# A change to a kernel

A Trainium2 kernel in raw Bass. Each change is traced through the code before it is run; then its result is given, and at the end why.

## The inputs

From the reference program:

~~~python
kernel_name = 'mk_decoder_preln_d2_seqx_r8_58d4a9'
~~~

The reference program's inputs, by name, type and shape:

~~~text
x: float32 [4, 512, 128]
ctx_1024: float32 [4, 32, 128]
fside_BxSxS2_0: float32 [4, 512, 32]
mask_Bx1xS2_ik0: int32 [4, 1, 32]
mask_BxSxS2_ik1: int32 [4, 512, 32]
L0_attn_w_qkv: float32 [128, 384]
L0_attn_wo: float32 [128, 128]
L0_attn_lambda_q1: float32 [8]
L0_attn_lambda_q2: float32 [8]
L0_attn_lambda_k1: float32 [8]
L0_attn_lambda_k2: float32 [8]
L0_attn_norm_w: float32 [16, 8]
L0_ffn_gate_w: float32 [8, 128]
L0_ffn_gate_up_proj: float32 [8, 128, 256]
L0_ffn_down_proj: float32 [8, 128, 128]
L1_attn_Wq: float32 [128, 1024]
L1_attn_Wk: float32 [128, 256]
L1_attn_Wv: float32 [128, 256]
L1_attn_Wo: float32 [1024, 128]
L1_xattn_wq_k: float32 [128, 128]
L1_xattn_wq_b: float32 [128]
L1_xattn_wk_k: float32 [128, 128]
L1_xattn_wk_b: float32 [128]
L1_xattn_wv_k: float32 [128, 128]
L1_xattn_wv_b: float32 [128]
L1_xattn_wo_k: float32 [128, 128]
L1_xattn_wo_b: float32 [128]
L1_ffn_wg_red: float32 [16, 128]
L1_ffn_wg: float32 [8, 16]
L1_ffn_w1: float32 [8, 128, 512]
L1_ffn_b1: float32 [8, 512]
L1_ffn_w2: float32 [8, 512, 128]
L1_ffn_b2: float32 [8, 128]
~~~

## The kernel

This version passes the check below. Parts that the changes do not touch are left out, as marked.

~~~python
from contextlib import ExitStack
import concourse.bass as bass
from concourse import mybir
F32 = mybir.dt.float32
BF16 = mybir.dt.bfloat16
I32 = mybir.dt.int32
ALU = mybir.AluOpType
ACT = mybir.ActivationFunctionType
AX_X = mybir.AxisListType.X
P = 128
B, S, D = 4, 512, 128
SB = S // P
NT = B * SB
KEYS = 32
E = 8
# ... lines 16 to 23 left out
def wait(eng, sem, value):
    if isinstance(value, int) and value <= 0:
        return
    eng.wait_ge(sem, value)
# ... lines 28 to 32 left out
class Scope:
# ... lines 34 to 40 left out
    def sb(self, name, shape, dt=F32):
        return self.ctx.enter_context(self.nc.sbuf_tensor(f"{self.prefix}_{name}", shape, dt))
    def ps(self, name, shape, dt=F32):
        return self.ctx.enter_context(self.nc.psum_tensor(f"{self.prefix}_{name}", shape, dt))
    def sem(self, name):
        self.sems.append(self.nc.alloc_semaphore(f"{self.prefix}_{name}"))
        return self.sems[-1]
    def block(self):
        return self.ctx.enter_context(self.nc.Block())
class Chain:
    def __init__(self, eng, sem):
        self.eng, self.sem, self.n = eng, sem, 0
    def __call__(self, ins):
        self.n += 1
        ins.then_inc(self.sem, 1)
        self.eng.wait_ge(self.sem, self.n)
class LayerNorm:
    EPS = 1e-5
    def __init__(self, sc, g, psum, rows=None, tag="ln"):
        self.g, self.psum = g, psum
        self.rows = g.XN if rows is None else rows
        self.stats = sc.sb(tag + "_stats", [P, NT, 6])
        self.mv = sc.sb(tag + "_mv", [P, NT, 2])
        self.ve = sc.sb(tag + "_ve", [P, NT])
        self.rstd = sc.sb(tag + "_rstd", [P, NT])
# ... lines 66 to 71 stand in the diff
                x_ready(dve, b)
            for n in range(SB * b, SB * b + SB):
                dve.bn_stats(self.stats[:, n, :], self.g.X[:, n, :]).then_inc(self.stat, 1)
            for n in range(SB * b, SB * b + SB):
                dve.wait_ge(self.stat, n + 1)
                dve.bn_aggr(self.mv[:, n, :], self.stats[:, n, :]).then_inc(self.aggr, 1)
    def gpsimd(self, pool, batches=range(B)):
        for b in batches:
            t = slice(SB * b, SB * b + SB)
            pool.wait_ge(self.aggr, SB * (b + 1))
            pool.tensor_scalar(self.ve[:, t], self.mv[:, t, 1], self.EPS, None, ALU.add).then_inc(self.eps, 1)
            pool.wait_ge(self.eps, b + 1)
            pool.tensor_tensor(self.rstd[:, t], self.ve[:, t], self.g.mhalf[:, 0:SB], ALU.pow).then_inc(self.rstd_s, 1)
    def vector_norm(self, dve, batches=range(B)):
        for b in batches:
            dve.wait_ge(self.rstd_s, b + 1)
# ... lines 88 to 93 stand in the diff
            wait(pe, self.xt, b + 1 - len(self.psum))
            for t in range(SB):
                last = pe.transpose(self.psum[b % len(self.psum)][:, t * P:(t + 1) * P], self.rows[:, SB * b + t, 0:D],
                                    self.g.ident[:, :])
            last.then_inc(self.turned, 1)
    def scalar(self, act, batches=range(B)):
        for b in batches:
            act.wait_ge(self.turned, b + 1)
            act.activation(self.g.XT[:, b * S:(b + 1) * S], self.psum[b % len(self.psum)][:, :], ACT.Copy
                           ).then_inc(self.xt, 1)
    def vector_copy(self, dve, b):
        dve.wait_ge(self.turned, b + 1)
        dve.tensor_copy(self.g.XT[:, b * S:(b + 1) * S], self.psum[b % len(self.psum)][:, :]).then_inc(self.xt, 1)
    def ready(self, eng, b):
        eng.wait_ge(self.xt, b + 1)
FH = 512
FC = FH // P
# ... lines 111 to 127 left out
def stage_project0(nc, g, dram, out):
    with ExitStack() as ctx:
        sc = Scope(nc, ctx, "p0")
        bank = [sc.ps(f"bank{i}", [P, 512]) for i in range(2)]
        ln = LayerNorm(sc, g, [sc.ps(f"ln{i}", [P, 512]) for i in range(2)])
# ... lines 133 to 137 left out
        x_in = [sc.sem(f"x_in{b}") for b in range(B)]
        w_in, const, tok0, tok1, qkv, s_hi, s_v, s_rest, s_mid, s_lo = (
            sc.sem(n) for n in ("w_in", "const", "q_padded", "k_padded", "qkv", "hi_done", "v_done", "rest_done", "mid_done",
# ... lines 141 to 143 left out
        small_in, s_small, s_smallc = sc.sem("small_in"), sc.sem("small_turned"), sc.sem("small_copied")
        placed = {n: sc.sem("placed_" + n) for n in ("pool", "act", "act_hi", "dve")}
        block = sc.block()
        def placements(n, which, part):
            buf = {"hi": hi, "mid": mid, "lo": lo}[part]
            tok, slots, col = {"q": (g.q_tok, Q_SLOTS, 0), "k": (g.k_tok, K_SLOTS, D)}[which]
            units = slice(QUADS * (n // SB), QUADS * (n // SB) + QUADS)
# ... lines 151 to 158 left out
        def _(sp):
            for b in range(B):
                sp.dma_start(g.X[:, SB * b:SB * b + SB, :],
# ... lines 162 to 197 left out
        def _(dve):
# ... lines 199 to 202 left out
            ln.vector_norm(dve)
# ... lines 204 to 220 left out
        def _(pe):
# ... lines 222 to 224 left out
            for n in range(NT):
                ln.ready(pe, n // SB)
# ... lines 227 to 229 left out
                pe.matmul(bank[n % 2][:, 0:3 * D], g.XT[:, n * P:(n + 1) * P], wqkv[:, :],
# ... lines 231 to 262 left out
def stage_attention0(nc, g):
    with ExitStack() as ctx:
        sc = Scope(nc, ctx, "a0")
        rows = [sc.ps(f"rows{i}", [P, 2, S]) for i in range(2)]
        turned = [sc.ps(f"turned{i}", [P, S]) for i in range(3)]
        acc = sc.ps("acc", [P, S])
        rows16 = [r[:, 0, :].bitcast(BF16) for r in rows]
# ... lines 270 to 293 left out
        quarter = [rows[0][:, 0, :], rows[0][:, 1, :], rows[1][:, 0, :], rows[1][:, 1, :]]
# ... lines 295 to 297 left out
        ln = LayerNorm(sc, g, own)
        ln2 = LayerNorm(sc, g, own, tag="ln2")
        diag = sc.sb("diag", [P, B, SB, D])
        mask = sc.sb("mask", [P, B, KEYS], I32)
        bias = sc.sb("bias", [P, B, KEYS])
# ... lines 303 to 306 left out
        (lastc, last_ms, last_rt, last_done, nw_in, nws, used, laid, zero, diag_in, mask_in, s_bias, s_y, s_res, s_lg, s_l1, s_nm, s_z, s_e, s_sum, s_r, s_w, s_wt,
         s_o, s_x) = (sc.sem(n) for n in (
            "last_chain", "last_squares", "last_root", "last_placed", "nw_in", "nw_scaled", "o_used", "laid_out", "diag_zero", "diag_in", "mask_in", "bias", "projected", "residual", "logits",
            "biased", "max", "shifted", "exp", "sum", "cross_recip", "w_turned", "w_copied", "cross_out", "cross_residual"))
# ... lines 311 to 314 left out
        (row_in, row_out, turn_in, turn_out, cut, nm, pv, os_, rl, vgs, comb, pc, vzero, lam_in, lam) = (
            sc.sem(n) for n in (
# ... lines 317 to 342 left out
        def turn_items(i):
            items = []
            for k in range(16):
                items += [("out", 0)] if k == 9 and has_out(i) else []
                items += [("shift", 0)] if k == 15 and has_row(i) else []
# ... lines 348 to 374 left out
        def _(pe):
# ... lines 376 to 386 left out
            def row_pair(at, what, i, r):
# ... lines 388 to 392 left out
                for jj in range(2):
                    j = (p % 2) * 2 + jj
                    q = slice(32 * j, 32 * j + 32)
                    last = pe.matmul(rows[n % 2][:, jj, :], qk[i % 3][q, 0, sb * P:(sb + 1) * P], qk[i % 3][q, 1, :],
# ... lines 397 to 406 left out
            def turn_tile(i, r, k):
                n = turn_item(i, ("exp", k))
                if k == 0:
                    pe.wait_ge(turn_out, turn_item(i - 1, ("shift", 0)) + 1 + TURNS0 * r)
                wait(pe, turn_out, n - 2 + TURNS0 * r)
                tb, j = k // 4, (k + 2) % 4
                q = slice(32 * j, 32 * j + 32)
# ... lines 414 to 423 left out
            def shift_turn(i, r):
                n = turn_item(i, ("shift", 0))
# ... lines 426 to 449 left out
            def logits_of(b):
                ln.ready(pe, b)
                for t in range(SB):
                    n = SB * b + t
                    last = pe.matmul(own[b][:, t * KEYS:(t + 1) * KEYS], g.XT[:, n * P:(n + 1) * P],
# ... lines 455 to 467 left out
            def rows_turn2(b):
                pe.wait_ge(s_l1, b + 1)
                ln2.tensor(pe, (b,))
# ... lines 471 to 523 left out
        def _(dve):
# ... lines 525 to 532 left out
            def pair_max(i, n, r, p):
                dve.wait_ge(row_in, n + 1 + ROWS * r)
                dve.tensor_reduce(nmax[i % 2][:, p // 2, (p % 2) * 2:(p % 2) * 2 + 2], rows[n % 2][:, :, :], AX_X,
# ... lines 536 to 552 left out
            def residual(b):
                dve.wait_ge(s_y, b + 1)
                x = g.X[:, SB * b:SB * b + SB, :]
# ... lines 556 to 558 left out
            def soften(b):
                dve.wait_ge(s_lg, b + 1)
                dve.wait_ge(s_bias, 1)
                dve.scalar_tensor_tensor(out=cw[:, b], in0=own[b][:, 0:SB * KEYS].rearrange("p (t k) -> p t k", k=KEYS),
                                         scalar=float(D) ** -0.5, in1=spread(bias[:, b, :], 1, SB), op0=ALU.mult,
                                         op1=ALU.add).then_inc(s_l1, 1)
                dve.wait_ge(s_l1, b + 1)
# ... lines 566 to 573 left out
            def cross_add(b):
                dve.wait_ge(s_o, b + 1)
                dve.wait_ge(s_r, b + 1)
                for t in range(SB):
                    x = g.X[:, SB * b + t, :]
# ... lines 579 to 581 left out
            def stats2(b):
                dve.wait_ge(s_x, b + 1)
                ln2.vector_stats(dve, None, (b,))
            def before_last():
                residual(0)
                residual(1)
                ln.vector_norm(dve, (0,))
                residual(2)
                ln.vector_norm(dve, (1,))
                ln.vector_copy(dve, 0)
                ln.vector_norm(dve, (2,))
# ... lines 593 to 623 left out
            ln.vector_norm(dve, (3,))
# ... lines 625 to 634 left out
            ln2.vector_norm(dve, (0,))
            cross_add(3)
            stats2(3)
            ln2.vector_norm(dve, (1, 2, 3))
        @block.scalar
        def _(act):
# ... lines 641 to 645 left out
            def body(i, r):
                if has_out(i) and not has_turn(i):
                    copy_acc(i, r)
                for what, k in turn_items(i):
# ... lines 650 to 653 left out
                    if what == "exp":
# ... lines 655 to 657 left out
                        act.activation(probs[:, (tb % 2) * 4 + j, :], turned[n % 3][:, :], ACT.Exp,
                                       scale=float(HD0) ** -0.5).then_inc(turn_out, 1)
# ... lines 660 to 684 left out
            ln2.scalar(act)
        @block.gpsimd
        def _(pool):
# ... lines 688 to 700 left out
            def body(i, r):
# ... lines 702 to 737 left out
                if i == 1:
# ... lines 739 to 743 left out
                    pool.tensor_scalar(bias[:, :, :], mask[:, :, :], -1e9, None, ALU.mult).then_inc(s_bias, 1)
# ... lines 745 to 777 left out
            ln2.gpsimd(pool)
class Router:
    def __init__(self, sc, g):
# ... lines 781 to 783 left out
        self.pick = [sc.sb(f"rt_pick{i}", [P, NT, E]) for i in range(2)]
# ... lines 785 to 787 left out
        self.logit_s, self.shifted, self.exp, self.chain, self.done = (
            sc.sem(n) for n in ("rt_logits", "rt_shifted", "rt_exp", "rt_chain", "rt_done"))
    def scalar(self, act):
        act.wait_ge(self.shifted, 1)
        act.activation(self.p[:, :, :], self.p[:, :, :], ACT.Exp).then_inc(self.exp, 1)
    def softmax(self, dve, link, logits):
        dve.wait_ge(self.logit_s, 1)
        link(dve.tensor_reduce(self.v[:, :], logits, AX_X, ALU.max, negate=True))
        dve.tensor_tensor(self.p[:, :, :], logits, spread(self.v[:, :], 2, E), ALU.add).then_inc(self.shifted, 1)
# ... lines 797 to 800 left out
    def first_largest(self, dve, link, p, score, pick):
# ... lines 802 to 805 left out
        link(dve.tensor_tensor(pick[:, :, :], self.t[:, :, :], spread(self.v[:, :], 2, E), ALU.is_equal))
    def top2(self, dve, logits, eps):
        link = Chain(dve, self.chain)
        self.softmax(dve, link, logits)
        one, two = self.pick
# ... lines 811 to 816 left out
        for last in (False, True):
# ... lines 818 to 824 left out
    def top1(self, dve, logits):
        link = Chain(dve, self.chain)
        self.softmax(dve, link, logits)
        self.first_largest(dve, link, self.p[:, :, :], self.score, self.pick[0])
        dve.tensor_tensor(self.route[:, :, :].rearrange("p e n -> p n e"), self.pick[0][:, :, :],
                          spread(self.score[:, :], 2, E), ALU.mult).then_inc(self.done, 1)
def stage_mixture0(nc, g):
    with ExitStack() as ctx:
        sc = Scope(nc, ctx, "m0")
        route_ps = sc.ps("route_logits", [P, 512])
# ... lines 835 to 844 left out
        s_gu, s_silu, s_h, s_dn, s_x = (sc.sem(n) for n in ("gate_up", "silu", "hidden", "down", "residual"))
        small_in, blank_s, blank_d, hm = (sc.sem(n) for n in ("small_in", "blank_set", "slots_blank", "constants"))
# ... lines 847 to 864 left out
        def _(pe):
            def route_logits():
                for n in range(NT):
                    last = pe.matmul(route_ps[:, n * E:(n + 1) * E], g.XT[:, n * P:(n + 1) * P], g.gwt[:, :],
                                     start=True, stop=True)
                last.then_inc(rt.logit_s, 1)
# ... lines 871 to 878 left out
            def body(r, first):
                for u in range(2 * B):
# ... lines 881 to 886 left out
                    for half, dst in ((0, gate[k]), (1, up[k])):
                        last = pe.matmul(dst[:, :], wgu[u // B][:, half * D:(half + 1) * D],
                                         g.XT[:, b * S:(b + 1) * S], start=True, stop=True)
                    last.then_inc(s_gu, 1)
                    if first and u == 0:
                        route_logits()
# ... lines 893 to 908 left out
        def _(dve):
            def add(t, e, u):
                dve.wait_ge(s_dn, t + 1)
                for i in range(SB):
                    n = SB * (u % B) + i
                    x = g.X[:, n, :]
# ... lines 915 to 980 left out
def stage_attention1(nc, g):
    with ExitStack() as ctx:
        sc = Scope(nc, ctx, "a1")
# ... lines 984 to 987 left out
        ln = LayerNorm(sc, g, turn)
        LAG, RING = 3, 4
# ... lines 990 to 1004 left out
        w_q_in = [sc.sem(f"wq_in{i}") for i in range(2)]
        copied = [sc.sem(f"turn_copied{j}") for j in range(2)]
        (wv_in, wo_in, cz, v_mm, v_ev, vcp, pj, pje, s_s, mx, ex, ri, scl, tps, pvs, cte, ys, ye) = (
            sc.sem(n) for n in (
# ... lines 1009 to 1072 left out
        def _(pe):
            ln.tensor(pe)
            pe.wait_ge(wv_in, 16)
            for n in range(NT):
                ln.ready(pe, n // SB)
                wait(pe, v_ev, n - 3)
                pe.matmul(score[n // 2 % 2][:, n % 2, 0:HKV * HD1], g.XT[:, n * P:(n + 1) * P], wv[:, :],
# ... lines 1080 to 1082 left out
            def project(i, r, which):
# ... lines 1084 to 1088 left out
                x = g.XT[:, b * S:(b + 1) * S] if isinstance(b, int) else g.XT[:, bass.ds(b * S, S)]
                pe.matmul(misc[:, :], w, x, start=True, stop=True).then_inc(pj, 1)
            def scores_of(i, r, it):
# ... lines 1092 to 1096 left out
                for j in range(2):
                    h = slice(HD1 * j, HD1 * j + HD1)
# ... lines 1099 to 1165 left out
        def _(act):
# ... lines 1167 to 1172 left out
            def copy_projection(i, r, which):
                act.wait_ge(pj, 3 * i + which + 1 + 6 * r)
                if which == 0:
                    act.activation(k_s[i % 2][:, :], misc[:, :], ACT.Copy, scale=float(HD1) ** -0.5).then_inc(pje, 1)
# ... lines 1177 to 1180 left out
            def exp_of(i, r, it):
                t, width = ITEMS * i + it, (BLOCKS[it % SB] + 1) * P
                act.wait_ge(mx, t + 1 + 2 * ITEMS * r)
                wait(act, tps, 2 * (t - RING + 1) + 4 * ITEMS * r)
                for j in range(2):
                    act.activation(prob[t % RING][:, j, 0:width], score[t % 2][:, j, 0:width], ACT.Exp,
                                   bias=nmax[:, t % RING, j:j + 1], accum_out=rsum[:, t % RING, j:j + 1]).then_inc(ex, 1)
# ... lines 1188 to 1198 left out
            def body(i, r):
                for it in range(ITEMS):
# ... lines 1201 to 1205 left out
                    if has_unit(i):
                        exp_of(i, r, it)
# ... lines 1208 to 1219 left out
        def _(dve):
            ln.vector_stats(dve)
            ln.vector_norm(dve)
# ... lines 1223 to 1238 left out
            def body(i, r):
                for it in range(ITEMS):
# ... lines 1241 to 1250 left out
                    if it == 5 and has_last(i):
                        b = batch_of(i - 1, r)
                        dve.wait_ge(ys, i + 2 * r)
                        x = (g.X[:, SB * b:SB * b + SB, :] if isinstance(b, int) else
                             g.X[:, bass.ds(b * SB, SB), :])
# ... lines 1256 to 1264 left out
def stage_cross1_mixture1(nc, g, out):
    with ExitStack() as ctx:
        sc = Scope(nc, ctx, "c1")
        proj = sc.ps("proj", [P, S])
# ... lines 1269 to 1272 left out
        ln = LayerNorm(sc, g, [proj, proj])
        hmask = sc.sb("hmask", [P, H2])
        bias = sc.sb("bias", [P, NT, KEYS])
        ctx4 = sc.sb("ctx4", [P, B, 4, KEYS])
        kt = sc.sb("kt", [P, B, KEYS])
        kd = sc.sb("kd", [P, B, H2, KEYS])
        vd = sc.sb("vd", [P, B, G2, W2])
        qt = sc.sb("qt", [P, B, S])
        w = [sc.sb(f"w{i}", [P, H2, KEYS]) for i in range(3)]
        wg = [sc.sb(f"wg{i}", [P, H2, KEYS]) for i in range(2)]
        wt = [sc.sb(f"wt{i}", [P, G2, P]) for i in range(2)]
        nmax = sc.sb("nmax", [P, 3, H2])
        rsum = sc.sb("rsum", [P, 2, SB, H2])
        on = [sc.sb(f"on{i}", [P, SB, D]) for i in range(2)]
        ot = [sc.sb(f"ot{i}", [P, S]) for i in range(2)]
        (hm, vz, s_bias, c4, s_kt, s_ktc, s_kd, s_v, s_vd, s_q, s_qc, s_lg, s_l1, s_nm, s_z, s_e, s_sum,
         s_r, s_w, s_wt, s_wtc, s_o, s_on, s_ot, s_otc, s_y, s_x, s_xb) = (sc.sem(n) for n in (
            "head_mask", "v_zeroed", "bias", "ctx4", "k_projected", "k_copied", "k_placed",
            "v_projected", "v_placed", "q_projected", "q_copied", "logits", "biased", "max", "shifted", "exp", "sum",
            "recip", "gated", "w_turned", "w_copied", "out", "out_normed", "out_turned", "out_copied", "y",
            "residual", "bias_added"))
# ... lines 1294 to 1302 stand in the diff
        route_t, bias_ps = flat[5], [proj[:, :], flat[0]]
        wge = sc.sb("wge", [P, E])
        wsq = sc.sb("wsq", [E, GD])
        wnorm = sc.sb("wnorm", [E, 4])
        wgu = sc.sb("wgu", [E, GD])
        wgut = sc.sb("wgut", [GD, E])
        b1t = sc.sb("b1t", [P, E, FC])
        rp = sc.sb("rp", [P, NT, E])
        rv = sc.sb("rv", [P, NT])
        rtop = sc.sb("rtop", [P, NT, E])
        pick16 = sc.sb("pick16", [P, NT, E], BF16)
        rts = sc.sb("rts", [P, NT, E])
        rtt = sc.sb("rtt", [P, P])
        ones8 = sc.sb("ones8", [P, E])
        tiles_i = sc.sb("tiles_i", [P, E], I32)
        tiles = sc.sb("tiles", [P, E])
# ... lines 1319 to 1340 left out
        xs_in = [sc.sem(f"xs_in{t}") for t in range(TILES1)]
        back = [sc.sem(f"back{b}") for b in range(B)]
        y_out = [sc.sem(f"y_out{i}") for i in range(4)]
        (prep, wn, wnd, prep_c, r_logit, r_shift, r_exp, s_pick, s_rank, chain, s_pos, s_rts, s_rtt, s_rttc, s_bo, s_bx,
         s_map, s_b1, scat, s_id, s_xp, s_xc, s_w1, s_up, s_h, s_dn, s_ys, s_fin, stored) = (sc.sem(n) for n in (
             "prepared", "norm_pool", "norm", "prep_copied", "route_logits", "route_shifted", "route_exp", "picked",
# ... lines 1347 to 1352 left out
        def width(p): return PASSES[p][1] - PASSES[p][0]
        def span(p): return slice(*PASSES[p])
        STATS, NORM, TURN, PROJ = {1: 2, 5: 3}, {2: 2, 6: 3}, {0: 1, 3: 2, 7: 3}, {1: 1, 4: 2, 8: 3}
# ... lines 1356 to 1359 left out
        def _(sp):
# ... lines 1361 to 1370 left out
            for b in range(B):
                sp.wait_ge(s_fin, b + 1)
                sp.dma_start(out[b].rearrange("(t p) d -> p t d", p=P), g.X[:, SB * b:SB * b + SB, :]).then_inc(stored, 16)
            sp.wait_ge(stored, 16 * B)
        @block.gpsimd
        def _(pool):
# ... lines 1377 to 1382 left out
                               pattern=[[HD2, H2]], channel_multiplier=-1).then_inc(hm, 1)
            pool.memset(vd[:, :, :, :], 0.0).then_inc(vz, 1)
            pool.wait_ge(g.c1_in, 16 * C1_LOADS)
            pool.tensor_scalar(bias[:, :, :], g.c1_mask[:, :, :], -1.0, 1e9, ALU.add, ALU.mult).then_inc(s_bias, 1)
            ln.gpsimd(pool, (0, 1))
            for step in range(STEPS):
                s = step
                if has(s):
                    pool.wait_ge(s_nm, s + 1)
                    pool.tensor_tensor(w[s % 3][:, :, :], w[s % 3][:, :, :], spread(nmax[:, s % 3, :], 2, KEYS),
                                       ALU.add).then_inc(s_z, 1)
                s = step - 1
                if has(s):
                    pool.wait_ge(s_e, s + 1)
                    wait(pool, s_wt, s - 1)
                    pool.tensor_tensor(wg[s % 2][:, :, :], w[s % 3][:, :, :], spread(g.c1_gp[:, s, :], 1, H2),
# ... lines 1399 to 1406 stand in the diff
                if step == 4:
                    pool.wait_ge(wnd, 3)
# ... lines 1409 to 1425 stand in the diff
                pool.indirect_dma_start(out=y_d, out_offset=bass.IndirectOffsetOnAxis(ap=token[:, t:t + 1], axis=0),
                                        in_=ysb[:, t % 4, :], in_offset=None).then_inc(y_out[t % 4], 16)
        @block.tensor
        def _(pe):
            def turn_rows(b):
                wait(pe, s_qc, b)
                ln.tensor(pe, (b,))
            def project(b):
                ln.ready(pe, b)
                pe.matmul(proj[:, :], g.c1["wq"][:, :], g.XT[:, b * S:(b + 1) * S], start=True, stop=True).then_inc(s_q, 1)
            def logits_of(s):
                b, t = batch(s), s % SB
                if t == 0:
                    pe.wait_ge(s_qc, b + 1)
                    pe.wait_ge(s_kd, b + 1)
# ... lines 1441 to 1454 stand in the diff
                n0, w = PASSES[p][0], width(p)
                pe.matmul(rank_ps[p][:, 0:w, :], g.m1_below[:, :], pick16[:, span(p), :], start=True, stop=False,
                          skip_group_check=True)
                for k in range(w):
                    last = pe.matmul(rank_ps[p][:, k + 1:w + 1, :], g.m1_ones16[:, :], spread(pick16[:, n0 + k, :], 1, w - k),
                                     start=False, stop=(k == w - 1), skip_group_check=True)
                last.then_inc(s_rank, 1)
            pe.wait_ge(g.c1_in, 16 * C1_LOADS)
            pe.matmul(logits[0][:, 0:4, :].rearrange("p h k -> p (h k)"), g.c1["wk"][:, :], g.ctx_t[:, :], start=True,
                      stop=True).then_inc(s_kt, 1)
            pe.wait_ge(c4, 1)
            for b in range(B):
                last = pe.matmul(o_ps[:, b, :], ctx4[:, b].rearrange("p a k -> p (a k)"), g.c1["wv"][:, :],
                                 start=True, stop=True)
            last.then_inc(s_v, 1)
            turn_rows(0)
            project(0)
            logits_of(0)
            for step in range(STEPS):
                if has(step + 1):
                    logits_of(step + 1)
                if step in TURN:
                    turn_rows(TURN[step])
                if step in PROJ:
                    project(PROJ[step])
                s = step - 2
                if has(s):
                    pe.wait_ge(s_w, s + 1)
                    wait(pe, s_wtc, s - 1)
                    for a in range(G2):
# ... lines 1485 to 1490 stand in the diff
                    pe.wait_ge(s_wtc, s + 1)
                    if t == 0:
                        pe.wait_ge(s_vd, 1)
                        wait(pe, s_on, b)
                    for a in range(G2):
                        last = pe.matmul(o_ps[:, t, a * W2:(a + 1) * W2], wt[s % 2][:, a, :], vd[:, b, a, :],
                                         start=True, stop=True)
                    last.then_inc(s_o, 1)
                s = step - 4
                if closes(s):
                    b = batch(s)
                    pe.wait_ge(s_on, b + 1)
                    wait(pe, s_x, b)
                    for t in range(SB):
                        last = pe.transpose(tail[:, t * P:(t + 1) * P], on[b % 2][:, t, :], g.ident[:, :])
                    last.then_inc(s_ot, 1)
                s = step - 5
                if closes(s):
                    b = batch(s)
                    pe.wait_ge(s_otc, b + 1)
                    for t in range(SB):
                        last = pe.matmul(tail[:, t * P:(t + 1) * P], ot[b % 2][:, t * P:(t + 1) * P], g.c1["wo"][:, :],
                                         start=True, stop=True)
                    last.then_inc(s_y, 1)
                if step == 9:
                    pe.wait_ge(s_qc, B)
                    pe.wait_ge(wnd, 6)
                    pe.transpose(proj[:, 0:E * FC], g.m1_b1r[:, :], g.ident[0:E * FC, 0:E * FC]).then_inc(prep, 1)
                    pe.transpose(proj[0:GD, P:P + E], wgu[:, :], g.ident[0:E, 0:E]).then_inc(prep, 1)
# ... lines 1520 to 1546 stand in the diff
                          start=True, stop=True).then_inc(s_bo, 1)
            def turn_of(t):
                pe.wait_ge(xs_in[t], 16)
                wait(pe, s_xc, t - 1)
                pe.transpose(xps[t % 2][:, 0:P], xs[:, t, 0:D], g.ident[:, :]).then_inc(s_xp, 1)
            def up_of(t):
                pe.wait_ge(s_w1, t + 1)
                pe.wait_ge(s_xc, t + 1)
                wait(pe, s_h, FC * (t - 1))
                for f in range(FC):
                    last = pe.matmul(up[t % 2][:, f, :], w1[t % 3][:, f * P:(f + 1) * P], xst[t % 2][:, :],
                                     start=True, stop=True)
                last.then_inc(s_up, 1)
            def down_of(t):
                wait(pe, s_ys, t - 1)
                e = pe.value_load(eid_i[0:1, t:t + 1], min_val=0, max_val=E - 1)
                for f in range(FC):
# ... lines 1564 to 1579 left out
        def _(act):
            def copy_q(b):
                act.wait_ge(s_q, b + 1)
                act.activation(qt[:, b, :], proj[:, :], ACT.Identity, bias=g.c1_bqk[:, 0:1]).then_inc(s_qc, 1)
            def exp_of(p):
                act.wait_ge(r_shift, p + 1)
                act.activation(rp[:, span(p), :], rp[:, span(p), :], ACT.Exp).then_inc(r_exp, 1)
            act.wait_ge(g.c1_in, 16 * C1_LOADS)
            act.wait_ge(s_kt, 1)
            act.activation(kt[:, :, :].rearrange("p b k -> p (b k)"),
                           logits[0][:, 0:4, :].rearrange("p h k -> p (h k)"), ACT.Identity,
                           bias=g.c1_bqk[:, 1:2]).then_inc(s_ktc, 1)
            ln.scalar(act, (0,))
            copy_q(0)
            for step in range(STEPS):
# ... lines 1595 to 1600 left out
                    act.wait_ge(s_wt, s + 1)
                    wait(act, s_o, s - 1)
                    act.activation(wt[s % 2][:, :, :], turn[s % 2][:, :, :], ACT.Copy).then_inc(s_wtc, 1)
                s = step
                if has(s):
                    act.wait_ge(s_z, s + 1)
                    act.activation(w[s % 3][:, :, :], w[s % 3][:, :, :], ACT.Exp).then_inc(s_e, 1)
                s = step - 4
                if closes(s):
                    b = batch(s)
                    act.wait_ge(s_ot, b + 1)
                    wait(act, s_y, b - 1)
                    act.activation(ot[b % 2][:, :], tail[:, :], ACT.Copy).then_inc(s_otc, 1)
                if step == 9:
                    act.wait_ge(prep, 2)
                    act.activation(b1t[:, :, :].rearrange("p e f -> p (e f)"), proj[:, 0:E * FC], ACT.Copy).then_inc(prep_c, 1)
                    act.activation(wgut[:, :], proj[0:GD, P:P + E], ACT.Copy).then_inc(prep_c, 1)
# ... lines 1618 to 1634 stand in the diff
            act.wait_ge(s_b1, 2)
            for t in range(T):
                wait(act, s_dn, t - 1)
                act.wait_ge(s_up, t + 1)
                for f in range(FC):
                    act.activation(hid[t % 2][:, f, :], up[t % 2][:, f, :], ACT.Gelu, bias=b1s[:, t, f:f + 1]
                                   ).then_inc(s_h, 1)
        @block.vector
        def _(dve):
            dve.memset(ones8[:, :], 1.0).then_inc(wnd, 1)
            dve.memset(wnorm[:, 1:2], 0.5).then_inc(wnd, 1)
            dve.tensor_copy(ctx4[:, :, :, :], spread(g.ctx_t[:, :].rearrange("p (b k) -> p b k", k=KEYS), 2, 4)
                            ).then_inc(c4, 1)
            ln.vector_stats(dve, None, (0,))
            ln.vector_stats(dve, None, (1,))
            ln.vector_norm(dve, (0,))
            dve.wait_ge(s_ktc, 1)
            dve.wait_ge(hm, 3)
            def place_keys(b):
                dve.tensor_tensor(kd[:, b, :, :], spread(kt[:, b, :], 1, H2), spread(hmask[:, :], 2, KEYS), ALU.mult
# ... lines 1655 to 1660 stand in the diff
            for q in range(HG):
                rows, cols = slice(KEYS * q, KEYS * q + KEYS), slice(q * HD2, (q + 1) * HD2)
                last = dve.tensor_tensor(vd[rows, :, :, cols], o_ps[rows, :, :].rearrange("p b (a w) -> p b a w", w=W2)[:, :, :, cols],
                                         spread(g.c1["bv"][rows, :].rearrange("p (a w) -> p a w", w=W2)[:, :, cols], 1, B),
                                         ALU.add)
            last.then_inc(s_vd, 1)
            link = Chain(dve, chain)
            def choose(p):
                dve.wait_ge(r_logit, p + 1)
                logit = gate_ps[p][:, 0:width(p) * E].rearrange("p (n e) -> p n e", e=E)
                link(dve.tensor_reduce(rv[:, span(p)], logit, AX_X, ALU.max, negate=True))
                dve.tensor_tensor(rp[:, span(p), :], logit, spread(rv[:, span(p)], 2, E), ALU.add).then_inc(r_shift, 1)
            def pick(p):
                n, q, top = span(p), rp[:, span(p), :], rtop[:, span(p), :]
                dve.wait_ge(r_exp, p + 1)
                link(dve.reduce_sum(rv[:, n], q, AX_X))
                link(dve.reciprocal(rv[:, n], rv[:, n]))
                link(dve.tensor_tensor(q, q, spread(rv[:, n], 2, E), ALU.mult))
                link(dve.tensor_reduce(xe[:, n, D + 1], q, AX_X, ALU.max))
                link(dve.tensor_tensor(top, q, spread(xe[:, n, D + 1], 2, E), ALU.is_equal))
                link(dve.tensor_tensor(top, top, spread(g.rank[:, :], 1, width(p)), ALU.mult))
                link(dve.tensor_reduce(rv[:, n], top, AX_X, ALU.max))
                dve.tensor_tensor(pick16[:, n, :], top, spread(rv[:, n], 2, E), ALU.is_equal).then_inc(s_pick, 1)
            def place_rows(p):
                n, w = span(p), width(p)
                dve.wait_ge(s_rank, p + 1)
                link(dve.tensor_tensor(place[:, n, :], rank_ps[p][:, 0:w, :], spread(cnt[:, :], 1, w), ALU.add))
                link(dve.tensor_tensor(place[:, n, :], place[:, n, :], pick16[:, n, :], ALU.mult))
                link(dve.reduce_sum(pos[:, n], place[:, n, :], AX_X))
                link(dve.tensor_tensor(cnt[:, :], cnt[:, :], rank_ps[p][:, w, :], ALU.add))
                dve.tensor_copy(pos_i[:, n], pos[:, n]).then_inc(s_pos, 1)
            dve.wait_ge(s_bias, 1)
            for step in range(STEPS):
                if step == 3:
                    dve.wait_ge(wnd, 2)
                    dve.tensor_tensor_reduce(out=wsq[:, :], in0=wg_n[:, :], in1=wg_n[:, :], scale=1.0, scalar=0.0,
# ... lines 1697 to 1699 left out
                    dve.tensor_scalar(wnorm[:, 2:3], wnorm[:, 2:3], 1e-4, None, ALU.max).then_inc(wnd, 1)
                    dve.wait_ge(wnd, 4)
                    dve.reciprocal(wnorm[:, 3:4], wnorm[:, 2:3]).then_inc(wnd, 1)
                    dve.wait_ge(wnd, 5)
                    dve.tensor_scalar(wgu[:, :], wg_n[:, :], wnorm[:, 3:4], None, ALU.mult).then_inc(wnd, 1)
                s = step
                if has(s):
                    dve.wait_ge(s_lg, s + 1)
                    wait(dve, s_w, s - 2)
                    dve.tensor_tensor(w[s % 3][:, :, :], logits[s % 3][:, :, :], spread(bias[:, s, :], 1, H2),
                                      ALU.add).then_inc(s_l1, 1)
                    dve.wait_ge(s_l1, s + 1)
                    dve.tensor_reduce(nmax[:, s % 3, :], w[s % 3][:, :, :], AX_X, ALU.max, negate=True).then_inc(s_nm, 1)
                s = step - 1
                if has(s):
                    b, t = batch(s), s % SB
                    dve.wait_ge(s_e, s + 1)
# ... lines 1717 to 1728 stand in the diff
                    dve.wait_ge(s_sum, SB * (b + 1))
                    dve.reciprocal(rsum[:, b % 2, :, :], rsum[:, b % 2, :, :]).then_inc(s_r, 1)
                    dve.wait_ge(s_o, SB * (b + 1))
                    dve.wait_ge(s_r, b + 1)
                    wait(dve, s_ot, b - 1)
                    dve.tensor_tensor(on[b % 2][:, :, :].rearrange("p t (h d) -> p (t h) d", d=HD2),
                                      o_ps[:, :, :].rearrange("p t (h d) -> p (t h) d", d=HD2),
                                      spread(rsum[:, b % 2, :, :].rearrange("p t h -> p (t h)"), 2, HD2),
                                      ALU.mult).then_inc(s_on, 1)
                s = step - 6
                if closes(s):
                    b = batch(s)
                    dve.wait_ge(s_y, b + 1)
                    dve.wait_ge(s_xb, b + 1)
                    x = g.X[:, SB * b:SB * b + SB, :]
# ... lines 1744 to 1768 stand in the diff
            link(dve.scalar_tensor_tensor(out=tiles[:, :], in0=g.m1_which[:, :], scalar=-float(NT), in1=tend[:, :],
                                          op0=ALU.mult, op1=ALU.add))
            link(dve.tensor_tensor_scan(tend[:, :], ones8[:, :], tiles[:, :], 0.0, ALU.mult, ALU.add))
            link(dve.tensor_tensor(past[:, :, :], spread(tend[:, :], 1, T), spread(g.m1_nth[:, :], 2, E), ALU.is_le))
            link(dve.reduce_sum(eid[:, :], past[:, :, :], AX_X))
            link(dve.tensor_scalar(eid[:, :], eid[:, :], float(E - 1), None, ALU.min))
            dve.tensor_copy(eid_i[:, :], eid[:, :]).then_inc(s_map, 1)
            link(dve.tensor_tensor(past[:, :, :], spread(g.m1_which[:, :], 1, T), spread(eid[:, :], 2, E), ALU.is_equal))
            link(dve.tensor_tensor(shift_e[:, :], tiles[:, :], tend[:, :], ALU.subtract))
            link(dve.scalar_tensor_tensor(out=shift_e[:, :], in0=g.m1_which[:, :], scalar=float(NT), in1=shift_e[:, :],
                                          op0=ALU.mult, op1=ALU.add))
            link(dve.tensor_tensor(moved[:, :, :], past[:, :, :], spread(shift_e[:, :], 1, T), ALU.mult))
            link(dve.reduce_sum(row[:, :], moved[:, :, :], AX_X))
            link(dve.tensor_tensor(row[:, :], row[:, :], g.m1_nth[:, :], ALU.add))
            link(dve.tensor_scalar(row[:, :], row[:, :], float(P), None, ALU.mult))
            dve.tensor_copy(row_i[:, :], row[:, :]).then_inc(s_map, 1)
# ... lines 1785 to 1812 left out
            for b in range(B):
                dve.wait_ge(s_bo, b + 1)
                x = g.X[:, SB * b:SB * b + SB, :]
# ... lines 1816 to 1825 left out
            for b in range(B):
                dve.wait_ge(back[b], 16)
                x = g.X[:, SB * b:SB * b + SB, :]
                dve.tensor_tensor(x, x, yg[:, SB * b:SB * b + SB, :], ALU.add).then_inc(s_fin, 1)
def decoder(nc, dram, out, stages=6):
    with ExitStack() as ctx:
        sc = Scope(nc, ctx, "g")
        g = Globals()
        g.dram = dram
        g.X = sc.sb("X", [P, NT, D])
        g.XN = sc.sb("XN", [P, NT, D])
        g.XT = sc.sb("XT", [P, B * S])
# ... lines 1838 to 1846 left out
        g.m0_in = [sc.sem(f"m0_in{i}") for i in range(2)]
        g.weights = {"wo0": (g.wo0[:, :], dram["L0_attn_wo"])}
        g.w_in = {name: sc.sem("in_" + name) for name in g.weights}
        g.m1_in = sc.sem("m1_in")
# ... lines 1851 to 1854 left out
        g.c1_in = sc.sem("c1_in")
# ... lines 1856 to 1897 left out
~~~

## The check

Each version is built for the chip and then run in the instruction-level simulator with its race detector on. The run must end, and the outputs must be finite and agree with the reference within bounds. A version can fail by a data race, a semaphore race, a deadlock, NaN or inf, wrong values, a read of memory that it has not written, or a refusal by the build. The simulator fills memory that was never written with NaN and refuses most reads of bytes that still belong to an earlier tile. The race detector takes semaphore waits and drains, with what follows from them, as order. Queue order serves between TensorE's matmuls and transposes, except in the row-tile case below; on another engine it does not order a compute instruction's write after an earlier compute instruction's read, whatever the distance. It also counts as data races, when nothing orders them, two engines on one PSUM bank and 32-partition quadrant, reads included; two matmuls from different row tiles of one tiling mode into one bank and quadrant; and two Pool instructions in which different Q7 cores both read or both write the same 16 partitions, the cores being counted from each operand's start partition. A wait on an engine's compute instruction covers its earlier compute instructions. Most reads of SBUF or PSUM bytes last written under another tensor's name are refused, padding included.

## Change 1, to the kernel above

~~~diff
--- before.py
+++ after.py
@@ -66,6 +66,8 @@
         self.stat, self.aggr, self.eps = sc.sem(tag + "_stat"), sc.sem(tag + "_aggr"), sc.sem(tag + "_eps")
         self.rstd_s, self.norm = sc.sem(tag + "_rstd"), sc.sem(tag + "_norm")
         self.turned, self.xt = sc.sem(tag + "_turned"), sc.sem(tag + "_xt")
+        self.shift, self.shift_s = sc.sb(tag + "_shift", [P, NT]), sc.sem(tag + "_shift")
+        self.shifted = {}
     def vector_stats(self, dve, x_ready=None, batches=range(B)):
         for b in batches:
             if x_ready is not None:
@@ -88,6 +90,21 @@
             for n in range(SB * b, SB * b + SB):
                 dve.tensor_scalar(self.rows[:, n, 0:D], self.g.X[:, n, :], self.mv[:, n, 0:1],
                                   self.rstd[:, n:n + 1], ALU.subtract, ALU.mult).then_inc(self.norm, 1)
+    def gpsimd_bias(self, pool, batches=range(B)):
+        for b in batches:
+            t = slice(SB * b, SB * b + SB)
+            pool.wait_ge(self.rstd_s, b + 1)
+            pool.tensor_tensor(self.shift[:, t], self.mv[:, t, 0], self.rstd[:, t], ALU.mult).then_inc(self.shift_s, 1)
+            self.shifted[b] = 2 * len(self.shifted) + 2
+            pool.wait_ge(self.shift_s, self.shifted[b] - 1)
+            pool.tensor_scalar(self.shift[:, t], self.shift[:, t], -1.0, None, ALU.mult).then_inc(self.shift_s, 1)
+    def scalar_norm(self, act, batches=range(B)):
+        for b in batches:
+            act.wait_ge(self.rstd_s, b + 1)
+            act.wait_ge(self.shift_s, self.shifted[b])
+            for n in range(SB * b, SB * b + SB):
+                act.activation(self.rows[:, n, 0:D], self.g.X[:, n, :], ACT.Identity, bias=self.shift[:, n:n + 1],
+                               scale=self.rstd[:, n:n + 1]).then_inc(self.norm, 1)
     def tensor(self, pe, batches=range(B)):
         for b in batches:
             pe.wait_ge(self.norm, SB * (b + 1))
@@ -1294,9 +1311,9 @@
         xe, wg_n, cnt = g.m1_xe, g.m1_wg, g.m1_cnt
         ln2 = LayerNorm(sc, g, [proj], rows=xe, tag="lm")
         flat = [t[:, :, :].rearrange("p a b -> p (a b)") for t in (*logits, *turn, o_ps)]
-        gate_ps = [flat[1], flat[2], flat[0]]
+        gate_ps = [proj[:, :], flat[1], flat[2], flat[0]]
         rank_ps = [bank[:, P:2 * P].rearrange("p (n e) -> p n e", e=E) for bank in gate_ps]
-        PASSES = [(0, 2 * SB), (2 * SB, 3 * SB), (3 * SB, NT)]
+        PASSES = [(SB * b, SB * b + SB) for b in range(B)]
         up = [bank.rearrange("p (f q) -> p f q", q=P) for bank in flat[3:5]]
         xps = [flat[1], flat[2]]
         down = [tail[:, :], flat[5]]
@@ -1399,8 +1416,9 @@
                                        ALU.mult).then_inc(s_w, 1)
                 if step in STATS:
                     ln.gpsimd(pool, (STATS[step],))
-                if step % SB == 0 and 1 <= step // SB <= B:
-                    b = step // SB - 1
+                    ln.gpsimd_bias(pool, (STATS[step],))
+                if step % SB == 2 and step // SB < B:
+                    b = step // SB
                     pool.wait_ge(ln.norm, SB * (b + 1))
                     x = g.X[:, SB * b:SB * b + SB, :]
                     pool.tensor_tensor(x, x, spread(g.c1["bo"][:, :], 1, SB), ALU.add).then_inc(s_xb, 1)
@@ -1409,17 +1427,20 @@
                     pool.tensor_tensor(wnorm[:, 2:3], wnorm[:, 0:1], wnorm[:, 1:2], ALU.pow).then_inc(wn, 1)
                 if step in (10, 14):
                     ln2.gpsimd(pool, (step // SB - 2,))
+                    ln2.gpsimd_bias(pool, (step // SB - 2,))
             def scatter(p, n0, n1):
                 pool.wait_ge(s_pos, p + 1)
                 for n in range(n0, n1):
                     pool.indirect_dma_start(out=xs_d, out_offset=bass.IndirectOffsetOnAxis(ap=pos_i[:, n:n + 1], axis=0),
                                             in_=xe[:, n, :], in_offset=None).then_inc(scat, 16)
             ln2.gpsimd(pool, (2,))
-            scatter(0, 0, SB)
+            ln2.gpsimd_bias(pool, (2,))
+            scatter(0, 0, SB - 1)
             ln2.gpsimd(pool, (3,))
-            scatter(0, SB, 2 * SB)
-            scatter(1, *PASSES[1])
-            scatter(2, *PASSES[2])
+            ln2.gpsimd_bias(pool, (3,))
+            scatter(0, SB - 1, SB)
+            for b in range(1, B):
+                scatter(b, *PASSES[b])
             for t in range(T):
                 pool.wait_ge(s_id, t + 1)
                 pool.wait_ge(s_ys, t + 1)
@@ -1441,14 +1462,14 @@
                 wait(pe, s_l1, s - 2)
                 pe.matmul(logits[s % 3][:, :, :].rearrange("p h k -> p (h k)"), qt[:, b, t * P:(t + 1) * P],
                           kd[:, b].rearrange("p h k -> p (h k)"), start=True, stop=True).then_inc(s_lg, 1)
-            def route_logits(p, batches):
-                pe.wait_ge(s_l1, NT)
-                for b in batches:
-                    ln2.ready(pe, b)
-                    for n in range(SB * b, SB * b + SB):
-                        k = n - PASSES[p][0]
-                        last = pe.matmul(gate_ps[p][:, k * E:(k + 1) * E], g.XT[:, n * P:(n + 1) * P], wge[:, :],
-                                         start=True, stop=True)
+            def route_logits(b):
+                if b:
+                    pe.wait_ge(s_l1, NT)
+                ln2.ready(pe, b)
+                for k in range(SB):
+                    n = SB * b + k
+                    last = pe.matmul(gate_ps[b][:, k * E:(k + 1) * E], g.XT[:, n * P:(n + 1) * P], wge[:, :],
+                                     start=True, stop=True)
                 last.then_inc(r_logit, 1)
             def rank_of(p):
                 pe.wait_ge(s_pick, p + 1)
@@ -1485,6 +1506,9 @@
                         last = pe.transpose(turn[s % 2][:, a, :],
                                             wg[s % 2][:, a * HG:(a + 1) * HG, :].rearrange("p h k -> p (h k)"), g.ident[:, :])
                     last.then_inc(s_wt, 1)
+                if step == 17:
+                    pe.wait_ge(s_pos, 1)
+                    ln2.tensor(pe, (1,))
                 s = step - 3
                 if has(s):
                     b, t = batch(s), s % SB
@@ -1520,27 +1544,29 @@
                 if step == 10:
                     pe.wait_ge(prep_c, 2)
                     pe.matmul(proj[:, 2 * P:2 * P + E], g.m1_wgr[:, :], wgut[:, :], start=True, stop=True).then_inc(prep, 1)
-                if step == 12:
+                if step == 11:
                     pe.wait_ge(prep_c, 3)
                     ln2.tensor(pe, (0,))
-                if step == 16:
-                    ln2.tensor(pe, (1,))
-                if step == 17:
-                    route_logits(0, (0, 1))
+                if step == 12:
+                    route_logits(0)
+                if step == 15:
+                    rank_of(0)
+                if step == 18:
+                    route_logits(1)
                 if step == 19:
-                    rank_of(0)
                     ln2.tensor(pe, (2,))
                 if step == 20:
-                    route_logits(1, (2,))
+                    rank_of(1)
+                    route_logits(2)
             ln2.tensor(pe, (3,))
-            route_logits(2, (3,))
-            rank_of(1)
             rank_of(2)
+            route_logits(3)
+            rank_of(3)
             pe.wait_ge(s_rts, 1)
             pe.wait_ge(s_x, B)
             pe.transpose(route_t[:, 0:P], rts[:, :, :].rearrange("p n e -> p (n e)"), g.ident[:, :]).then_inc(s_rtt, 1)
             pe.wait_ge(s_rttc, 1)
-            pe.wait_ge(s_pos, 3)
+            pe.wait_ge(s_pos, B)
             for b in range(B):
                 wait(pe, s_bx, b - 1)
                 pe.matmul(bias_ps[b % 2], rtt[:, :], g.m1_b2d[:, SB * b:SB * b + SB, :].rearrange("p n d -> p (n d)"),
@@ -1618,17 +1644,27 @@
                 if step == 10:
                     act.wait_ge(prep, 3)
                     act.activation(wge[:, :], proj[:, 2 * P:2 * P + E], ACT.Copy).then_inc(prep_c, 1)
-                if step == 12:
+                if step in NORM:
+                    ln.scalar_norm(act, (NORM[step],))
+                if step == 10:
+                    ln2.scalar_norm(act, (0,))
+                if step == 11:
                     ln2.scalar(act, (0,))
-                if step == 16:
+                if step == 13:
+                    exp_of(0)
+                if step == 15:
+                    ln2.scalar_norm(act, (1,))
+                if step == 17:
                     ln2.scalar(act, (1,))
-                if step == 17:
-                    exp_of(0)
+                if step == 18:
+                    ln2.scalar_norm(act, (2,))
                 if step == 19:
+                    exp_of(1)
                     ln2.scalar(act, (2,))
-            exp_of(1)
+            exp_of(2)
+            ln2.scalar_norm(act, (3,))
             ln2.scalar(act, (3,))
-            exp_of(2)
+            exp_of(3)
             act.activation(warm[:, :], g.mhalf[:, 0:1], ACT.Gelu)
             act.wait_ge(s_rtt, 1)
             act.activation(rtt[:, :], route_t[:, 0:P], ACT.Copy).then_inc(s_rttc, 1)
@@ -1655,6 +1691,8 @@
                                   ).then_inc(s_kd, 1)
             place_keys(0)
             ln.vector_norm(dve, (1,))
+            for b in range(1, B):
+                place_keys(b)
             dve.wait_ge(s_v, 1)
             dve.wait_ge(vz, 1)
             dve.wait_ge(g.c1_in, 16 * C1_LOADS)
@@ -1717,12 +1755,8 @@
                     if t == 0:
                         wait(dve, s_on, b - 1)
                     dve.reduce_sum(rsum[:, b % 2, t, :], w[s % 3][:, :, :], AX_X).then_inc(s_sum, 1)
-                if step % SB == 0 and 1 <= step // SB + 1 < B:
-                    place_keys(step // SB + 1)
                 if step in STATS:
                     ln.vector_stats(dve, None, (STATS[step],))
-                if step in NORM:
-                    ln.vector_norm(dve, (NORM[step],))
                 s = step - 4
                 if closes(s):
                     b = batch(s)
@@ -1744,25 +1778,22 @@
                     dve.tensor_tensor(x, x, tail[:, :].rearrange("p (t d) -> p t d", d=D), ALU.add).then_inc(s_x, 1)
                     dve.wait_ge(s_x, b + 1)
                     ln2.vector_stats(dve, None, (b,))
-                if step == 11:
-                    ln2.vector_norm(dve, (0,))
-                if step == 15:
-                    ln2.vector_norm(dve, (1,))
-                if step == 17:
+                if step == 13:
                     choose(0)
-                if step == 18:
+                if step == 14:
                     pick(0)
+                if step == 16:
+                    place_rows(0)
                 if step == 19:
-                    ln2.vector_norm(dve, (2,))
-                if step == 20:
-                    place_rows(0)
-            choose(1)
-            ln2.vector_norm(dve, (3,))
-            pick(1)
+                    choose(1)
+                    pick(1)
             choose(2)
             place_rows(1)
             pick(2)
             place_rows(2)
+            choose(3)
+            pick(3)
+            place_rows(3)
             link(dve.tensor_scalar(tiles_i[:, :], cnt[:, :], float(P - 1), None, ALU.add))
             link(dve.tensor_scalar(tiles_i[:, :], tiles_i[:, :], 7, None, ALU.arith_shift_right))
             link(dve.tensor_copy(tend[:, :], tiles_i[:, :]))
~~~

### Trace

1. The hunks, in order.
 - `LayerNorm.__init__`: new SBUF `shift` [P, NT] (64 bytes per partition), semaphore `_shift`, Python dict `shifted`.
 - New `gpsimd_bias` (Pool writes `shift`) and `scalar_norm` (ScalarE writes `rows`, increments `norm`).
 - `gate_ps` gains `proj` as entry 0, so `rank_ps[0]` is `proj[:, 128:256]`; `PASSES` becomes four batches of 4.
 - Pool: bias calls after each `gpsimd`, the `bo` add moved from steps 4, 8, 12, 16 to 2, 6, 10, 14, new scatter split.
 - TensorE: `route_logits(b)`, new steps for turns, logits and ranks, `s_pos` wait of B.
 - ScalarE: norms added, exps moved to four passes.
 - VectorE: `place_keys(1..3)` before the loop, norms removed there, routing passes re-ordered.

2. New operands. `pool.tensor_tensor(self.shift[:, t], self.mv[:, t, 0], self.rstd[:, t], ALU.mult)` touches SBUF only, all starting at partition 0, so each Q7 core keeps its own partitions. `mv` is covered by the earlier `aggr` wait and `rstd` by `rstd_s >= b+1`. The in-place multiply by -1 waits `shifted[b] - 1`. Trips: `ln` b=2 sets 2 and waits 1; b=3 sets 4 and waits 3. `ln2` gives 2, 4, 6, 8. The dict is filled in the Pool function, which stands before the scalar one. The Activation takes `bias` and `scale` as [P,1] columns; the Trainium skill's ScalarE page gives func(scale·in + bias) with per-partition pointers, so the result is x·rstd − mean·rstd, the same normalisation. `ACT.Identity` with a pointer bias is already in `copy_q`. The space added is trivial.

3. Can `ln.norm`, now incremented by two engines, let a wait be met by the wrong increments? VectorE gives 1..8 through `vector_norm` of 0 and 1 before its loop. ScalarE at step 2 waits `rstd_s >= 3`, which Pool gives at step 1 after `aggr >= 12`, which VectorE gives in `vector_stats(2)` at its step 1, after the norms. A wait on an engine's compute instruction covers its earlier compute instructions, so increments 9..12 follow 8. Waits of 4 and 8 are met by VectorE alone, 12 and 16 by ScalarE. `ln2.norm` is ScalarE's alone.

4. Does the moved `bo` add overwrite rows still being read? Pool step 2 adds to batch 0 after `norm >= 4`; VectorE's statistics and norm of batch 0 precede that. Step 6 needs 8, step 10 needs 12 (ScalarE step 2), step 14 needs 16 (ScalarE step 6). ScalarE's reads of X are thus covered. VectorE's later add waits `s_xb >= b+1`; batch 0 comes at step 9 and batch 3 at step 21, both later. The final adds to X wait `s_bo`, behind `s_rttc`, a ScalarE instruction after all `scalar_norm` calls.

5. `turn_rows(2)` at TensorE step 3 needs `norm` 12, from ScalarE step 2. ScalarE step 2 needs `s_z` 3 and `s_wt` from TensorE step 2, not step 3. Step 7 with batch 3 is the same with ScalarE step 6 and Pool step 5. No cycle.

6. `place_keys(1..3)` before the loop: `s_ktc` and `hm` are waited just before `place_keys(0)`; each writes its own `kd[:, b]`. `logits_of` still waits `s_kd >= b+1`. Closed.

7. `proj` is the bank with most new uses. Step 9 writes the two prep transposes, step 10 the `wge` product. Step 11 waits `prep_c` 3, so ScalarE's three reads have ended; `ln2.tensor(0)` then fills the bank. `norm` 4 comes from ScalarE step 10, which issues it after its third `prep_c`. ScalarE step 11 copies and gives `xt` 1; step 12 waits that in `ln2.ready(pe, 0)` and writes `proj[:, 0:32]`. Dropping `s_l1` there is sound, as `proj` is not a logits bank, and `wge` was covered by `prep_c` 3.

8. Then VectorE step 13 reads `proj` after `r_logit` 1. Does `rank_of(0)` at step 15 collide with that read? It waits `s_pick` 1, incremented in `pick(0)` after `choose(0)` and after `r_exp`. `rank_ps[0]` holds 16 entries and entry 4 is the largest used. The Trainium skill's PSUM page says `first_mm` clears the bits of the whole bank, not the data; the logits have already been consumed, and entry 4 is overwritten by the first following product, then accumulated. `place_rows(0)` at VectorE step 16 reads under `s_rank` 1, its last bank read being the linked `cnt` add before `s_pos`. TensorE next touches `proj` at step 17, after `pe.wait_ge(s_pos, 1)`. This closes.

9. Deadlock through steps 12 to 17. TensorE 12 needs ScalarE 11; ScalarE 11 needs `s_ot` 2 and `turned` 1 of TensorE 11. VectorE 13 needs `s_y` 2 and `r_logit` 1 of TensorE 12. ScalarE 13 issues the attention exp, then waits `r_shift` 1 of VectorE 13. VectorE 14 waits `r_exp` 1; TensorE 15 waits `s_pick` of VectorE 14; VectorE 16 waits `s_rank` of TensorE 15. ScalarE 15's norm waits Pool 14, which waits `aggr` 8 of VectorE 13. TensorE 17's inserted block sits after its `s_wt` increment, so ScalarE 17 can pass its `s_wt` 16 wait and reach the copy of batch 1. The inserted block needs only VectorE 16 and ScalarE 15.

10. Steps 18 to 20. `route_logits(1)` uses `flat[1]` after `s_l1` 16 and `xt` 2. ScalarE 18 waits `rstd_s` 3, given by Pool after its loop from `aggr` 12 (VectorE 17). ScalarE 19 gives `s_otc` 4, then `exp_of(1)` needs `choose(1)` in VectorE 19; that step's `s_on` comes before `choose(1)`, so TensorE 19's `s_ot` is free. `ln2.tensor(2)` waits `norm` 12 and `xt` 2. TensorE 20 gives `s_y` 4, then waits `s_pick` 2 of VectorE 19. VectorE 21 needs `s_y` 4 only.

11. The tail. VectorE: `choose(2)` (`r_logit` 3 from step 20), `place_rows(1)` (`s_rank` 2 from step 20), `pick(2)` (`r_exp` 3), `place_rows(2)`. ScalarE: `exp_of(2)`, then norm 3, which needs Pool after `scatter(0, 0, 3)` (`s_pos` 1) and `aggr` 16 of VectorE 21. TensorE: turn 3, `rank_of(2)`, `route_logits(3)`, `rank_of(3)`. `place_rows(2)` needs `s_rank` 3, given before `route_logits(3)`; `choose(3)` needs `r_logit` 4. No engine waits on its own later work.

12. Reuse and scatter. `bias_ps` is `proj` and `flat[0]`, now `gate_ps[3]`; `s_pos >= B` covers the last read. `scatter` covers 0..2, 3, then 4..15, all sixteen columns once. It reads `xe`, now written by ScalarE; `s_pos` follows `s_rank`, `s_pick` and `r_exp`, the last a ScalarE instruction behind that batch's norm. VectorE's writes of `xe[:, n, D + 1]` lie outside columns 0..D−1.

13. Initialisation of `cnt` and the total of semaphores are in omitted lines; `place_rows(0)` moves from step 20 to 16, with no removed printed wait guarding `cnt`. Two semaphores more in this stage is slight growth.

14. No fault is found. The riskiest new access is the sharing of `proj` between routing and turns, closed by `pe.wait_ge(s_pos, 1)` before `ln2.tensor(pe, (1,))`. The mixed `norm` increments are next, closed by the `rstd_s` chain. The forecast is a pass.

Verdict before the run: it passes the check (chance of passing: 86 in 100).

### Result

The version passed the check. It also gave the right result on a Trainium2 chip.

## Why change 1 passed

A near version deadlocked:

~~~text
DeadlockException: Deadlock detected!
simulate(): machine quiescent with 12 timeline(s) still parked — deadlock:
  Core 0: PL waits for an instruction of its own.
  The program has branches, so an instruction said to be still to come may never run.
  Core 0: PL is stuck at I-9418 (TensorScalarPtr, kernel.py:98): c1_ln_shift (Sem112) is 1 and must be >= 5. PL I-9418 (TensorScalarPtr, kernel.py:98) would add 1, but PL is stuck at it; 2 more instructions would add to it.
  Core 0: DVE is stuck at I-11688 (TensorReduce, kernel.py:1755): c1_exp (Sem128) is 2 and must be >= 3. ACT I-11313 (Activation, kernel.py:1631) would add 1, but ACT is stuck at it; 13 more instructions would add to it.
[cut]
~~~

From that version to this one:

~~~diff
--- before.py
+++ after.py
@@ -68,4 +68,5 @@
         self.turned, self.xt = sc.sem(tag + "_turned"), sc.sem(tag + "_xt")
         self.shift, self.shift_s = sc.sb(tag + "_shift", [P, NT]), sc.sem(tag + "_shift")
+        self.shifted = {}
     def vector_stats(self, dve, x_ready=None, batches=range(B)):
         for b in batches:
@@ -95,10 +96,11 @@
             pool.wait_ge(self.rstd_s, b + 1)
             pool.tensor_tensor(self.shift[:, t], self.mv[:, t, 0], self.rstd[:, t], ALU.mult).then_inc(self.shift_s, 1)
-            pool.wait_ge(self.shift_s, 2 * b + 1)
+            self.shifted[b] = 2 * len(self.shifted) + 2
+            pool.wait_ge(self.shift_s, self.shifted[b] - 1)
             pool.tensor_scalar(self.shift[:, t], self.shift[:, t], -1.0, None, ALU.mult).then_inc(self.shift_s, 1)
     def scalar_norm(self, act, batches=range(B)):
         for b in batches:
             act.wait_ge(self.rstd_s, b + 1)
-            act.wait_ge(self.shift_s, 2 * b + 2)
+            act.wait_ge(self.shift_s, self.shifted[b])
             for n in range(SB * b, SB * b + SB):
                 act.activation(self.rows[:, n, 0:D], self.g.X[:, n, :], ACT.Identity, bias=self.shift[:, n:n + 1],
~~~

The near version broke at the count on `shift_s`. In this stage `ln.gpsimd_bias` runs only for the batches in `STATS`, 2 and 3, because batches 0 and 1 of `ln` are still normalised by `vector_norm`. The first call therefore starts from a semaphore at 0, whatever its batch number.

`self.shifted[b] = 2 * len(self.shifted) + 2` counts the calls made, so batch 2 gets 2 and Pool waits for 1; batch 3 gets 4 and waits for 3. `scalar_norm` reads the same stored value, so both engines agree. `ln2` runs all four batches in order and gets 2, 4, 6, 8.

The near version used `2 * b + 1`. For b=2 that is 5, while only the first multiply has incremented: the message reads "c1_ln_shift (Sem112) is 1 and must be >= 5". Pool is held at the very `tensor_scalar` that would add 1, so it waits on its own later work. VectorE's wait on `c1_exp` for 3 is the knock-on effect: the ScalarE Exp that would raise it is itself stuck, likely for want of Pool's next `s_z`. The rule comes from the code and the message: a threshold must not exceed the increments that can be made without passing that wait.

The trace in hindsight. The forecast was right. Step 2 decided it: it ran the `ln` trips as 2 with a wait of 1, then 4 with a wait of 3, and `ln2` as 2, 4, 6, 8, and saw that the dict is filled in the Pool function before the scalar one reads it. Those numbers recount correctly.

Step 14 is off in ranking only: it put the sharing of `proj` first and did not name the `shift_s` count, where the near version broke.

No step that the verdict rests on is false, but two say too much. Step 1 has bias calls after each `gpsimd`, while `ln.gpsimd(pool, (0, 1))` gets none. Step 10 says that VectorE 21 needs `s_y` 4 only, while the code also waits `s_xb` 4, which Pool gives at step 14. Step 13 rested on left-out lines for the setting of `cnt`; the simulator pass settles that doubt, and those of steps 7 to 11 about `proj` and deadlock, for the simulator. The chip run gave the right result.

To carry over. When a helper indexed by batch is called for only some batches, check that its semaphore thresholds count the increments actually issued before each wait rather than the batch number.
